# A change to a kernel

A Trainium2 kernel in Tile for eight cores. Each change is traced through the code before it is run; then its result is given, and at the end why.

## The inputs

From the reference program:

~~~python
kernel_name = 'mk_conv_preact_d2_conv_nchw128_7b6f99'
~~~

The reference program's inputs, by name, type and shape, before any split over the cores:

~~~text
x: bfloat16 [16, 128, 64, 64]
L0_conv_w_is: bfloat16 [512, 128]
L0_conv_b_is: bfloat16 [512]
L0_conv_w_ss: bfloat16 [512, 128, 2]
L0_conv_b_ss: bfloat16 [512]
L1_conv_pre_w: bfloat16 [4, 128]
L1_conv_pre_b: bfloat16 [4]
L1_conv_q_weights: bfloat16 [2, 4, 3]
L1_conv_post_w: bfloat16 [128, 4]
L1_conv_post_b: bfloat16 [128]
~~~

## The kernel

This version passes the check below. Lines that stand in the diff are not repeated here, as marked.

~~~python
import math
import ml_dtypes
import numpy as np
import concourse.bass as bass
from concourse import mybir
from concourse.libnrt import PhysicalAddress, get_dma_mask_from_physical, logical_to_physical_core_id
BF = mybir.dt.bfloat16
F32 = mybir.dt.float32
# ... lines 9 to 21 stand in the diff
    return {"x": (("core_a", "core_b", "hbm"), None, None, None)}
def _bit(i, w):
    return (i >> (3 - w)) & 1
def _cnot_perm(r):
    perm = []
    for i in range(16):
        b = [_bit(i, w) for w in range(4)]
        for w in range(4):
            if b[w]:
                b[(w + r) % 4] ^= 1
        perm.append(b[0] * 8 + b[1] * 4 + b[2] * 2 + b[3])
    return perm
def _consts():
    c1, c2 = _cnot_perm(1), _cnot_perm(2)
    inv1 = [0] * 16
    for i, v in enumerate(c1):
        inv1[v] = i
    coef = np.zeros((16, 2, 4, 16), np.float32)
    off = np.zeros((16, 2, 4, 16), np.float32)
    def ry(a, b):
        if a == b:
            return 0.5, math.pi / 2
        return (-0.5, 0.0) if a == 0 else (0.5, 0.0)
    for p in range(16):
        for j in range(16):
            for w in range(4):
                coef[p, 0, w, j], off[p, 0, w, j] = ry(_bit(inv1[p], w), _bit(j, w))
                coef[p, 1, w, j], off[p, 1, w, j] = ry(_bit(j, w), _bit(p, w))
    beta = np.zeros((16, 16, 24), np.float32)
    for p in range(16):
        for j in range(16):
            for w in range(4):
                beta[p, j, 12 + 3 * w] += 0.5 * (2 * _bit(p, w) - 1)
                beta[p, j, 3 * w + 2] += 0.5 * (2 * _bit(inv1[p], w) - 1)
                beta[p, j, 3 * w] += 0.5 * (2 * _bit(j, w) - 1)
    sgn = np.zeros((5, 128), np.float32)
    for k in range(128):
        i = k % 16
        for w in range(4):
            sgn[w, k] = 1 - 2 * _bit(c2[i], w)
        sgn[4, k] = 1.0
    group = np.zeros((128, 128), np.float32)
    for a in range(128):
        group[a, a // 4 * 4:a // 4 * 4 + 4] = 0.25
    mask = np.zeros((128, 8), np.float32)
    for a in range(128):
        mask[a, a // 16] = 1.0
    gm = np.zeros((128, 4), np.float32)
    for a in range(128):
        gm[a, a // 32] = 1.0
    c128 = np.concatenate([group, mask, np.full((128, 1), -0.5, np.float32), gm], 1)
    c16 = np.concatenate([coef.reshape(16, -1) / (2 * math.pi), off.reshape(16, -1) / (2 * math.pi),
                          beta.reshape(16, -1) / (2 * math.pi)], 1).astype(np.float32)
    ind = np.zeros((128, 4, HW), np.float32)
    for r in range(8):
        g = r % 4
        ind[r, SLOTS.index(g)] = 1.0 if g == GATE_G else 0.5
    return c128, c16, sgn, ind.reshape(128, -1), np.concatenate([np.eye(128, dtype=np.float32) * v for v in (1.0, 0.5, 0.25)], 1)
def kernel(tc, ins, outs):
    nc = tc.nc
    out = outs[0]
    c128_np, c16_np, sgn_np, ind_np, eye_np = _consts()
    cst = dict(
        c128=nc.inline_tensor(c128_np, name="c128"), c16=nc.inline_tensor(c16_np, name="c16"),
        sgn=nc.inline_tensor(sgn_np, name="sgn"), ind=nc.inline_tensor(ind_np.astype(ml_dtypes.bfloat16), name="ind"),
        eye=nc.inline_tensor(eye_np.astype(ml_dtypes.bfloat16), name="eye"))
    with tc.sbuf_pool(name="sb", bufs=1) as pool, tc.psum_pool(name="ps", bufs=1) as pp:
        land = [pool.tile([128, 7, NPIX], BF, name=f"land{b}") for b in range(2)]
        with tc.collective(replica_groups=[list(range(8))], shared_outs=[l[:] for l in land], sems=2 * NP) as cc:
            k = _Kernel(tc, nc, ins, pool, pp, cst)
            k.load()
            k.run()
            k.tail(0)
            k.finish_recurrence()
            _send(tc, nc, cc, out, k.xn[0], land[0], 0)
            k.tail(1)
            _send(tc, nc, cc, out, k.xn[1], land[1], 1)
def _send(tc, nc, cc, out, ob, land, b):
    def phys(base, r, node):
        return PhysicalAddress.from_phys(logical_to_physical_core_id(base + r, node), node_id=node)
    flat = [out[i].rearrange("c h w -> c (h w)") for i in range(16)]
    for arm in tc.SwitchCoreId([mybir.EngineType.Pool, mybir.EngineType.SP], n=256):
        r = arm.logical % 8
        base = arm.logical - r
        node = arm.node_id_4
        if r:
            p0 = phys(base, 0, node)
            m = get_dma_mask_from_physical(arm.pa.phys, p0.phys)
            for k in range(NP):
                s = slice(k * PW, (k + 1) * PW)
                cc.remote_dma(land[:, r - 1, s], ob[:, s], remote_sem=cc.sems[b * NP + k],
                              pid=p0.pnc, routing_id=p0.rid, dma_engine_mask=m)
        else:
            if b == 0:
                cc.wait_entry_barrier(synchronizes=[land[:]])
            tot = sum(bin(get_dma_mask_from_physical(phys(base, s, node).phys, arm.pa.phys)).count("1") for s in range(1, 8))
            for k in range(NP):
                s = slice(k * PW, (k + 1) * PW)
                nc.sync.dma_start(out=flat[b][:, s], in_=ob[:, s])
            for k in range(NP):
                s = slice(k * PW, (k + 1) * PW)
                cc.wait_inc(cc.sems[b * NP + k], tot, acquire=[land[:, :, s]])
                for q in range(7):
                    nc.sync.dma_start(out=flat[2 * (q + 1) + b][:, s], in_=land[:, q, s])
def _span(t):
    lo, hi = max(0, t - 63), min(63, t)
# ... lines 128 to 133 stand in the diff
        self.V, self.A, self.G, self.T = nc.vector, nc.scalar, nc.gpsimd, nc.tensor
        sbt = self.sbt
        self.xs = [sbt(f"xs{b}", [128, NPIX], BF) for b in range(2)]
        self.xn = [sbt(f"xn{b}", [128, NPIX], BF) for b in range(2)]
        self.hb = [sbt(f"hb{b}", [128, 66 * PIT], BF) for b in range(2)]
        self.bank = [[pp.tile([128, 512], F32, name=f"bk{b}{k}") for k in range(4)] for b in range(2)]
        self.F = [self.bank[b][0][:, 0:HW] for b in range(2)]
        self.IG = [self.bank[b][1][:, 0:2 * HW].rearrange("p (g r) -> p g r", g=2) for b in range(2)]
        self.O = [self.bank[b][2][:, 0:HW] for b in range(2)]
        self.E = [self.bank[b][3][:, 0:2 * HW].rearrange("p (g r) -> p g r", g=2) for b in range(2)]
        self.tf = [sbt(f"tf{b}", [128, HW]) for b in range(2)]
        self.tig = [sbt(f"tig{b}", [128, 2, HW]) for b in range(2)]
        self.to = [sbt(f"to{b}", [128, HW]) for b in range(2)]
        self.u = [sbt(f"u{b}", [128, HW]) for b in range(2)]
        self.tt = [sbt(f"tt{b}", [128, HW]) for b in range(2)]
        self.th = [sbt(f"th{b}", [128, HW]) for b in range(2)]
        self.st = [sbt(f"st{b}", [128, 16, 6]) for b in range(2)]
        self.st2 = [sbt(f"st2{b}", [128, 17, 6]) for b in range(2)]
        self.mv = [None, None]
    def sbt(self, name, shape, dt=F32):
        return self.pool.tile(shape, dt, name=name)
    def load(self):
        nc, ins, sbt, cst, G, V = self.nc, self.ins, self.sbt, self.cst, self.G, self.V
        x = ins["x"]
        ld = nc.sync.dma_start
        self.A.preload_act_table_set("silu_and_others")
# ... lines 160 to 165 stand in the diff
        self.gmat, self.mask, self.mhalf, self.gm = c128[:, 0:128], c128[:, 128:136], c128[:, 136:137], c128[:, 137:141]
        load_x(0, (3072, 4096))
        eyes = sbt("eye_s", [128, 3, 128], BF)
        ld(out=eyes[:].rearrange("p a b -> p (a b)"), in_=cst["eye"][:])
        self.eye, self.eye2, self.eye4 = (eyes[:, k, :] for k in range(3))
        self.wis_n = sbt("wis_n", [128, 4, 128], BF)
        ld(out=self.wis_n[:], in_=ins["L0_conv_w_is"].rearrange("(g o) i -> o g i", g=4))
        self.brow = sbt("brow", [128, 128], BF)
        V.memset(self.brow[:], 0.0)
        ld(out=self.brow[0:4, :], in_=ins["L0_conv_b_is"].rearrange("(g o) -> g o", g=4))
        ld(out=self.brow[4:8, :], in_=ins["L0_conv_b_ss"].rearrange("(g o) -> g o", g=4))
        self.wss_n = sbt("wss_n", [128, 4, 256], BF)
        ld(out=self.wss_n[:], in_=ins["L0_conv_w_ss"].rearrange("(g o) i k -> o g (i k)", g=4))
        self.ind = sbt("ind_s", [128, 4, HW], BF)
        ld(out=self.ind[:].rearrange("p a b -> p (a b)"), in_=cst["ind"][:])
        load_x(1, (0, 1024, 2048, 3072, 4096))
        for b in range(2):
            V.memset(self.hb[b][:, 0:PIT], 0.0)
            V.memset(self.hb[b][:, 0:65 * PIT].rearrange("p (r w) -> p r w", w=PIT)[:, :, 0:1], 0.0)
            V.memset(self.E[b], 0.0)
        self.ones = sbt("ones", [128, 128], BF)
# ... lines 187 to 205 stand in the diff
    def act_sums(self, b, o, n, acc):
        A = self.A
# ... lines 208 to 231 stand in the diff
    def double_piece(self, b, k):
        s = slice(k * 1024, (k + 1) * 1024)
        self.V.tensor_scalar(out=self.xs[b][:, s], in0=self.xs[b][:, s], scalar1=2.0, scalar2=None, op0=ALU.mult)
    def yadd(self, eng, b, r, n):
        hv = self.hb[b][:, (r + 1) * PIT:(r + n + 1) * PIT].rearrange("p (r w) -> p r w", w=PIT)[:, :, 1:PIT]
# ... lines 237 to 253 stand in the diff
            return
        lo, hi, n = _span(t)
        L = slice(lo, hi + 1)
        left = _dg(self.hb[b], (lo + 1) * PIT + (t - lo), n, PIT - 1)
        above = _dg(self.hb[b], lo * PIT + (t - lo) + 1, n, PIT - 1)
        for g, dst, last in ((GATE_F, self.F[b][:, L], True), (GATE_I, self.IG[b][:, 0, L], False),
                             (GATE_G, self.IG[b][:, 1, L], True), (GATE_O, self.O[b][:, L], True)):
            T.matmul(dst, lhsT=self.wss[:, 0, g, :], rhs=above, start=False, stop=False)
            T.matmul(dst, lhsT=self.wss[:, 1, g, :], rhs=left, start=False, stop=last)
    def gate_f(self, b, t):
        lo, hi, n = _span(t)
        L = slice(lo, hi + 1)
        self.A.activation(out=self.tf[b][:, L], in_=self.F[b][:, L], func=ACTF.Tanh)
    def gate_ig(self, b, t):
        lo, hi, n = _span(t)
        L = slice(lo, hi + 1)
        self.A.activation(out=self.tig[b][:, :, L], in_=self.IG[b][:, :, L], func=ACTF.Tanh)
    def gate_o(self, b, t):
        lo, hi, n = _span(t)
        L = slice(lo, hi + 1)
        self.A.activation(out=self.to[b][:, L], in_=self.O[b][:, L], func=ACTF.Tanh)
    def cell_u(self, b, t):
        lo, hi, n = _span(t)
        L = slice(lo, hi + 1)
        self.V.scalar_tensor_tensor(out=self.u[b][:, L], in0=self.tf[b][:, L], scalar=1.0, in1=self.E[b][:, t % 2, L], op0=ALU.add, op1=ALU.mult)
    def cell_t(self, b, t):
        lo, hi, n = _span(t)
        L = slice(lo, hi + 1)
        self.V.scalar_tensor_tensor(out=self.tt[b][:, L], in0=self.tig[b][:, 0, L], scalar=1.0, in1=self.tig[b][:, 1, L], op0=ALU.add, op1=ALU.mult)
    def cell_e(self, b, t):
        lo, hi, n = _span(t)
        L = slice(lo, hi + 1)
        self.V.scalar_tensor_tensor(out=self.E[b][:, (t + 1) % 2, L], in0=self.u[b][:, L], scalar=0.5, in1=self.tt[b][:, L], op0=ALU.mult, op1=ALU.add)
    def cell_th(self, b, t):
        lo, hi, n = _span(t)
        L = slice(lo, hi + 1)
        self.A.activation(out=self.th[b][:, L], in_=self.E[b][:, (t + 1) % 2, L], func=ACTF.Tanh, scale=0.5)
    def cell_h(self, b, t):
        lo, hi, n = _span(t)
        L = slice(lo, hi + 1)
        hout = _dg(self.hb[b], (lo + 1) * PIT + (t - lo) + 1, n, PIT - 1)
        self.V.scalar_tensor_tensor(out=hout, in0=self.to[b][:, L], scalar=1.0, in1=self.th[b][:, L], op0=ALU.add, op1=ALU.mult)
# ... lines 296 to 303 stand in the diff
            self._weights(0)
            self.mv[0] = self.stats_finish(self.st[0][:, 0:12, :], self.bank[0][3][:, 256:258], "n1_0", 1e-5, acc, 0.75)
# ... lines 306 to 404 stand in the diff
        if part == 0:
            self.wis = sbt("wis", [128, 4, 128], BF)
            self.wss = sbt("wss", [128, 2, 4, 128], BF)
            for g in range(4):
                T.matmul(pt[0][:, g, :], lhsT=self.wis_n[:, g, :], rhs=self.eye if g == GATE_G else self.eye2, start=True, stop=True)
            A.copy(out=self.wis[:], in_=pt[0])
            return
        for k in range(2):
            for g in range(4):
                T.matmul(pt[1 + k][:, g, :], lhsT=self.wss_n[:, g, :].rearrange("p (i k) -> p i k", k=2)[:, :, k],
                         rhs=self.eye2 if g == GATE_G else self.eye4, start=True, stop=True)
            A.copy(out=self.wss[:, k], in_=pt[1 + k])
    def _quantum_steps(self):
        V, A, G, T, sbt = self.V, self.A, self.G, self.T, self.sbt
        c16, bank = self.c16, self.bank
        self.prewT = sbt("prewT", [128, 4])
        self.gpost = sbt("gpost", [128, 4, 128], BF)
        gpS = sbt("gpS", [128, 128])
        self.pb8 = sbt("pb8", [128, 2, 4])
        self.ublk = [sbt(f"ublk{h}", [128, 128], BF) for h in range(2)]
        qw = sbt("qw", [16, 24])
        ang = sbt("ang", [16, 160])
        angk = sbt("angk", [16, 160])
        bt = sbt("bt", [16, 16, 24])
        sn = sbt("sn", [16, 160])
        kk = sbt("kk", [16, 2, 2, 16])
        wk = sbt("wk", [16, 2, 16])
        wrep = sbt("wrep", [16, 2, 8, 16])
        wc = [sbt(f"wc{c}", [16, 16]) for c in range(2)]
# ... lines 434 to 485 stand in the diff
        y = self.xs[b]
        self.yadd(V, b, 63, 1)
        self.stats_piece(self.st2, b, 16, 63 * HW, HW)
        nm, rs = self.stats_finish(self.st2[b][:], B[3][:, 256:258], f"n2_{b}", 4e-5)
        pm = sbt(f"pm{b}", [128, 2, 4])
        prew8 = self.prewT[:].unsqueeze(1).to_broadcast([128, 2, 4])
        V.tensor_scalar(out=pm[:], in0=prew8, scalar1=nm[:], scalar2=None, op0=ALU.mult)
        pwb = sbt(f"pwb{b}", [128, 2, 4], BF)
        V.tensor_scalar(out=pwb[:], in0=prew8, scalar1=rs[:], scalar2=None, op0=ALU.mult)
        nb = sbt(f"nb{b}", [128, 2, 4], BF)
        V.scalar_tensor_tensor(out=nb[:], in0=pm[:], scalar=rs[:], in1=self.pb8[:], op0=ALU.mult, op1=ALU.add)
        qk = sbt(f"qk{b}", [128, 32, 2, 4])
        sc = sbt(f"sc{b}", [128, 32, 2, 4])
        ab = sbt(f"ab{b}", [128, 2, 32, 2, 2])
        s16 = sbt(f"s16_{b}", [128, 32, 4, 4], BF)
        sTs = sbt(f"sTs{b}", [128, 4, 128], BF)
        P = sbt(f"P{b}", [128, 4, 2, 128], BF)
        nbf = nb[:].rearrange("p c w -> p (c w)").unsqueeze(1)
        def angles(bk, lo, hi):
            n = hi - lo
            xq = bk[:, 0:8 * n].rearrange("p (n e) -> p n e", e=8)
            T.matmul(bk[:, 0:8 * n], lhsT=self.eye, rhs=self.zero[:, 0:8 * n], start=True, stop=False)
            for k in range(n):
                T.matmul(xq[:, k], lhsT=y[:, (lo + k) * 128:(lo + k + 1) * 128], rhs=pwb[:], start=False, stop=False)
            T.matmul(xq, lhsT=self.ones[:], rhs=nbf.to_broadcast([128, n, 8]), start=False, stop=True)
            xv = xq.rearrange("p n (c w) -> p n c w", c=2)
            V.tensor_scalar(out=qk[:, lo:hi], in0=xv, scalar1=MAGIC, scalar2=None, op0=ALU.add)
            V.scalar_tensor_tensor(out=qk[:, lo:hi], in0=qk[:, lo:hi], scalar=MAGIC, in1=xv, op0=ALU.subtract, op1=ALU.subtract)
            A.activation(out=sc[:, lo:hi], in_=qk[:, lo:hi], func=ACTF.Sin, scale=-TWO_PI)
        def kron(lo, hi):
            n = hi - lo
            scv = sc[:, lo:hi]
            for e in range(2):
                V.tensor_tensor(out=ab[:, e, lo:hi], in0=scv[:, :, :, 2 * e:2 * e + 1].to_broadcast([128, n, 2, 2]),
                                in1=scv[:, :, :, 2 * e + 1].unsqueeze(2).to_broadcast([128, n, 2, 2]), op=ALU.mult)
        def state(j):
            J = slice(8 * j, 8 * j + 8)
            abv = ab[:, :, J].rearrange("p e n c d -> p e n (c d)")
            V.tensor_tensor(out=s16[:, J], in0=abv[:, 0].unsqueeze(3).to_broadcast([128, 8, 4, 4]),
                            in1=abv[:, 1].unsqueeze(2).to_broadcast([128, 8, 4, 4]), op=ALU.mult)
            sT = B[2][:].bitcast(BF)[:, 0:128]
            T.transpose(sT, s16[:, J].rearrange("p a c d -> p (a c d)"), self.eye)
            A.copy(out=sTs[:, j], in_=sT)
        def prob(j):
            psi = B[1][:, 0:256].rearrange("p (h n) -> p h n", h=2)
            for h in range(2):
                T.matmul(psi[:, h], lhsT=self.ublk[h][:], rhs=sTs[:, j], start=True, stop=True)
            A.activation(out=P[:, j], in_=psi, func=ACTF.Square)
        def post(j):
            s0, s1 = slice(j * 1024, j * 1024 + 512), slice(j * 1024 + 512, j * 1024 + 1024)
            fo0, fo1 = B[3][:], B[0][:]
            for m in range(4):
                T.matmul(fo0[:, m * 128:(m + 1) * 128], lhsT=self.gpost[:, m, :], rhs=P[:, j, 0, :], start=True, stop=True)
            for m in range(4):
                T.matmul(fo1[:, m * 128:(m + 1) * 128], lhsT=self.gpost[:, m, :], rhs=P[:, j, 1, :], start=False, stop=m == 3)
            V.scalar_tensor_tensor(out=self.xn[b][:, s0], in0=y[:, s0], scalar=0.5, in1=fo0, op0=ALU.mult, op1=ALU.add)
            A.copy(out=self.xn[b][:, s1], in_=fo1)
        def post_y(j):
            T.matmul(B[0][:], lhsT=self.eye2, rhs=y[:, j * 1024 + 512:j * 1024 + 1024], start=True, stop=False)
        angles(B[0], 0, 8)
        angles(B[1], 8, 32)
        kron(0, 8)
        state(0)
        post_y(0)
        kron(8, 32)
        prob(0)
        state(1)
        post(0)
        for j in range(1, 4):
            post_y(j)
            prob(j)
            if j < 3:
                state(j + 1)
            post(j)
~~~

## The check

Each version is built for the chip and then run in the instruction-level simulator with its race detector on. The run must end, and the outputs must be finite and agree with the reference within bounds. A version can fail by a data race, a semaphore race, a deadlock, NaN or inf, wrong values, a read of memory that it has not written, or a refusal by the build. The simulator fills memory that was never written with NaN and refuses most reads of bytes that still belong to an earlier tile. Tile gives a tile its slot at its first write; tiles of one tag take their slots in the order in which the code first writes them, while other ready work may be reordered; a deadlock over slots is found when the kernel is built.

## Change 1, to the kernel above

~~~diff
--- before.py
+++ after.py
@@ -9,13 +9,13 @@
 ALU = mybir.AluOpType
 ACTF = mybir.ActivationFunctionType
 MAGIC = 12582912.0
+XB = 2000
 TWO_PI = 6.283185
 HW = 64
 NPIX = HW * HW
 PIT = HW + 1
 NP = 4
 PW = NPIX // NP
-LAG = 8
 GATE_O, GATE_F, GATE_I, GATE_G = 0, 1, 2, 3
 SLOTS = (GATE_F, GATE_I, GATE_G, GATE_O)
 def input_shard_spec():
@@ -128,6 +128,27 @@
     return lo, hi, hi - lo + 1
 def _dg(ap, start, n, step):
     return ap[:, start:start + (n - 1) * step + 1:step]
+class _Sched:
+    def __init__(self, t0, pad):
+        self.busy = {e: [] for e in ("P", "A", "V", "G")}
+        self.ops = []
+        self.t0, self.pad = t0, pad
+    def put(self, eng, ready, dur, fn, pad=None):
+        pad = self.pad if pad is None else pad
+        t = max(ready, self.t0)
+        iv = self.busy[eng]
+        k = 0
+        for k, (a, b) in enumerate(iv):
+            if t + dur + pad <= a:
+                break
+            t = max(t, b)
+        else:
+            k = len(iv)
+        iv.insert(k, (t, t + dur))
+        self.ops.append((t, len(self.ops), fn))
+        return t + dur
+    def order(self):
+        return [(t, fn) for t, _, fn in sorted(self.ops, key=lambda o: o[:2])]
 class _Kernel:
     def __init__(self, tc, nc, ins, pool, pp, cst):
         self.tc, self.nc, self.ins, self.pool, self.pp, self.cst = tc, nc, ins, pool, pp, cst
@@ -160,6 +181,19 @@
         def load_x(b, cuts):
             for lo, hi in zip(cuts, cuts[1:]):
                 ld(out=self.xs[b][:, lo:hi], in_=x[b].rearrange("c h w -> c (h w)")[:, lo:hi])
+        self.qwb = sbt("qwb", [16, 24], BF)
+        G.dma_start(out=self.qwb[:], in_=ins["L1_conv_q_weights"].rearrange("l w c -> (l w c)").partition_broadcast(16))
+        self.c16 = sbt("c16s", [16, 128 + 128 + 384])
+        G.dma_start(out=self.c16[:], in_=cst["c16"][:])
+        self.prew = sbt("prew", [4, 128], BF)
+        G.dma_start(out=self.prew[:], in_=ins["L1_conv_pre_w"][:, :])
+        self.preb = sbt("preb", [128, 4], BF)
+        G.dma_start(out=self.preb[:], in_=ins["L1_conv_pre_b"][:].partition_broadcast(128))
+        self.postn = sbt("postn", [128, 5], BF)
+        G.dma_start(out=self.postn[:, 0:4], in_=ins["L1_conv_post_w"][:, :])
+        G.dma_start(out=self.postn[:, 4:5], in_=ins["L1_conv_post_b"].rearrange("(o a) -> o a", a=1))
+        self.sgn = sbt("sgn_s", [5, 128])
+        G.dma_start(out=self.sgn[:], in_=cst["sgn"][:])
         load_x(0, (0, 512, 1024, 2048, 3072))
         c128 = sbt("c128s", [128, 141])
         ld(out=c128[:], in_=cst["c128"][:])
@@ -187,19 +221,6 @@
         G.memset(self.ones[:], 1.0)
         self.zero = sbt("zero", [128, 192], BF)
         G.memset(self.zero[:], 0.0)
-        self.qwb = sbt("qwb", [16, 24], BF)
-        ld(out=self.qwb[:], in_=ins["L1_conv_q_weights"].rearrange("l w c -> (l w c)").partition_broadcast(16))
-        self.c16 = sbt("c16s", [16, 128 + 128 + 384])
-        ld(out=self.c16[:], in_=cst["c16"][:])
-        self.prew = sbt("prew", [4, 128], BF)
-        ld(out=self.prew[:], in_=ins["L1_conv_pre_w"][:, :])
-        self.preb = sbt("preb", [128, 4], BF)
-        ld(out=self.preb[:], in_=ins["L1_conv_pre_b"][:].partition_broadcast(128))
-        self.postn = sbt("postn", [128, 5], BF)
-        ld(out=self.postn[:, 0:4], in_=ins["L1_conv_post_w"][:, :])
-        ld(out=self.postn[:, 4:5], in_=ins["L1_conv_post_b"].rearrange("(o a) -> o a", a=1))
-        self.sgn = sbt("sgn_s", [5, 128])
-        ld(out=self.sgn[:], in_=cst["sgn"][:])
     def stats_piece(self, st, b, k, o=None, n=256):
         o = k * 256 if o is None else o
         self.V.bn_stats(out=st[b][:, k, :], in_=self.xs[b][:, o:o + n])
@@ -208,24 +229,33 @@
         junk = self.sbt(f"junk{b}_{o}", [128, n], BF)
         for k, (f, sc) in enumerate(((ACTF.Identity, 1.0 / (NPIX - n)), (ACTF.Square, (NPIX - n) ** -0.5))):
             A.activation(out=junk[:], in_=self.xs[b][:, o:o + n], func=f, scale=sc, accum_out=acc[:, k:k + 1])
-    def stats_finish(self, st, ps, name, eps, acc=None, frac=1.0):
+    def stats_stages(self, st, ps, name, eps, acc=None, frac=1.0):
         V, T, sbt = self.V, self.T, self.sbt
-        mv = sbt(name + "_mv", [128, 2])
-        V.bn_aggr(out=mv[:], in_=st)
-        V.scalar_tensor_tensor(out=mv[:, 1:2], in0=mv[:, 0:1], scalar=mv[:, 0:1], in1=mv[:, 1:2], op0=ALU.mult, op1=ALU.add)
-        if acc is not None:
-            T.matmul(ps, lhsT=self.gmat, rhs=acc[:], start=True, stop=False)
-        T.matmul(ps, lhsT=self.gmat, rhs=mv[:], start=acc is None, stop=True)
-        n2 = sbt(name + "_n2", [128, 1])
-        ee = sbt(name + "_ee", [128, 1])
-        nm = sbt(name + "_nmean", [128, 1])
-        V.tensor_scalar(out=n2[:], in0=ps[:, 0:1], scalar1=-frac * frac, scalar2=None, op0=ALU.mult)
-        V.tensor_scalar(out=ee[:], in0=ps[:, 1:2], scalar1=frac, scalar2=eps, op0=ALU.mult, op1=ALU.add)
-        V.scalar_tensor_tensor(out=ee[:], in0=n2[:], scalar=ps[:, 0:1], in1=ee[:], op0=ALU.mult, op1=ALU.add)
-        rs = sbt(name + "_rstd", [128, 1])
-        self.G.tensor_tensor(out=rs[:], in0=ee[:], in1=self.mhalf, op=ALU.pow)
-        V.tensor_scalar(out=nm[:], in0=ps[:, 0:1], scalar1=-frac, scalar2=None, op0=ALU.mult)
-        return nm, rs
+        mv, n2, ee = sbt(name + "_mv", [128, 2]), sbt(name + "_n2", [128, 1]), sbt(name + "_ee", [128, 1])
+        nm, rs = sbt(name + "_nmean", [128, 1]), sbt(name + "_rstd", [128, 1])
+        def mm():
+            if acc is not None:
+                T.matmul(ps, lhsT=self.gmat, rhs=acc[:], start=True, stop=False)
+            T.matmul(ps, lhsT=self.gmat, rhs=mv[:], start=acc is None, stop=True)
+        def moments():
+            V.tensor_scalar(out=n2[:], in0=ps[:, 0:1], scalar1=-frac * frac, scalar2=None, op0=ALU.mult)
+            V.tensor_scalar(out=ee[:], in0=ps[:, 1:2], scalar1=frac, scalar2=eps, op0=ALU.mult, op1=ALU.add)
+        return (nm, rs), [
+            ("V", 175, 127, lambda: V.bn_aggr(out=mv[:], in_=st)),
+            ("V", 130, 149, lambda: V.scalar_tensor_tensor(out=mv[:, 1:2], in0=mv[:, 0:1], scalar=mv[:, 0:1],
+                                                           in1=mv[:, 1:2], op0=ALU.mult, op1=ALU.add)),
+            ("P", 426, 197, mm),
+            ("V", 130, 127, moments),
+            ("V", 130, 150, lambda: V.scalar_tensor_tensor(out=ee[:], in0=n2[:], scalar=ps[:, 0:1], in1=ee[:],
+                                                           op0=ALU.mult, op1=ALU.add)),
+            ("G", 505, 80, lambda: self.G.tensor_tensor(out=rs[:], in0=ee[:], in1=self.mhalf, op=ALU.pow)),
+            ("V", 65, 127, lambda: V.tensor_scalar(out=nm[:], in0=ps[:, 0:1], scalar1=-frac, scalar2=None, op0=ALU.mult)),
+        ]
+    def stats_finish(self, *a, **k):
+        mv, stages = self.stats_stages(*a, **k)
+        for st in stages:
+            st[3]()
+        return mv
     def norm(self, b, lo, hi):
         nm, rs = self.mv[b]
         self.V.tensor_scalar(out=self.xn[b][:, lo:hi], in0=self.xs[b][:, lo:hi], scalar1=nm[:], scalar2=rs[:], op0=ALU.add, op1=ALU.mult)
@@ -237,17 +267,24 @@
         xv = self.xs[b][:, r * HW:(r + n) * HW].rearrange("p (r w) -> p r w", w=HW)
         eng.tensor_tensor(out=xv, in0=xv, in1=hv, op=ALU.add)
     def pre(self, b, t):
+        for part in "fgo":
+            self.pre_part(b, t, part)
+    def pre_part(self, b, t, part):
         T = self.T
         lo, hi, n = _span(t)
         L = slice(lo, hi + 1)
         xd = _dg(self.xn[b], t + 63 * lo, n, 63)
-        T.matmul(self.F[b][:, L], lhsT=self.brow[:], rhs=self.ind[:, 0, 0:n], start=True, stop=False)
-        T.matmul(self.F[b][:, L], lhsT=self.wis[:, GATE_F, :], rhs=xd, start=False, stop=t == 0)
-        T.matmul(self.IG[b][:, :, L], lhsT=self.brow[:], rhs=self.ind[:, 1:3, 0:n], start=True, stop=False)
-        T.matmul(self.IG[b][:, 0, L], lhsT=self.wis[:, GATE_I, :], rhs=xd, start=False, stop=False)
-        T.matmul(self.IG[b][:, 1, L], lhsT=self.wis[:, GATE_G, :], rhs=xd, start=False, stop=t == 0)
-        T.matmul(self.O[b][:, L], lhsT=self.brow[:], rhs=self.ind[:, 3, 0:n], start=True, stop=False)
-        T.matmul(self.O[b][:, L], lhsT=self.wis[:, GATE_O, :], rhs=xd, start=False, stop=t == 0)
+        last = t == 0
+        if part == "f":
+            T.matmul(self.F[b][:, L], lhsT=self.brow[:], rhs=self.ind[:, 0, 0:n], start=True, stop=False)
+            T.matmul(self.F[b][:, L], lhsT=self.wis[:, GATE_F, :], rhs=xd, start=False, stop=last)
+        elif part == "g":
+            T.matmul(self.IG[b][:, :, L], lhsT=self.brow[:], rhs=self.ind[:, 1:3, 0:n], start=True, stop=False)
+            T.matmul(self.IG[b][:, 0, L], lhsT=self.wis[:, GATE_I, :], rhs=xd, start=False, stop=False)
+            T.matmul(self.IG[b][:, 1, L], lhsT=self.wis[:, GATE_G, :], rhs=xd, start=False, stop=last)
+        else:
+            T.matmul(self.O[b][:, L], lhsT=self.brow[:], rhs=self.ind[:, 3, 0:n], start=True, stop=False)
+            T.matmul(self.O[b][:, L], lhsT=self.wis[:, GATE_O, :], rhs=xd, start=False, stop=last)
     def crit(self, b, t):
         T = self.T
         if t == 0:
@@ -296,8 +333,10 @@
     def run(self):
         tc, V, A, G, T, sbt = self.tc, self.V, self.A, self.G, self.T, self.sbt
         ET = mybir.EngineType
-        with tc.manual_schedule(engines={ET.PE, ET.Activation, ET.DVE}):
+        with tc.manual_schedule(engines={ET.PE, ET.Activation, ET.DVE, ET.Pool}):
+            self._plan()
             acc = sbt("acc", [128, 2])
+            self.q_head()
             self.act_sums(0, 1024, 1024, acc)
             for k, o in enumerate((0, 1, 2, 3, 8, 9, 10, 11, 12, 13, 14, 15)):
                 self.stats_piece(self.st, 0, k, o * 256)
@@ -306,99 +345,94 @@
             self._weights(1)
             self.norm(0, 0, 128)
             self.pre(0, 0)
-            after_h = {t: [] for t in range(127)}
-            mid = {t: [] for t in range(127)}
-            after_h[0].append(lambda: self.norm(0, 128, 1024))
-            for k in range(1, 4):
-                after_h[k].append(lambda k=k: self.norm(0, k * 1024, (k + 1) * 1024))
-            k = 0
-            for t in range(1, 8):
-                dst = [mid[t]] + ([after_h[t]] if t < 4 else [after_h[t]] * 2)
-                for d in dst:
-                    if k < 16:
-                        d.append(lambda k=k: self.stats_piece(self.st, 1, k))
-                        k += 1
-            assert k == 16
-            def fin():
-                self.mv[1] = self.stats_finish(self.st[1][:, 0:16, :], self.bank[1][3][:, 256:258], "n1_1", 1e-5)
-                self.norm(1, 0, 256)
-            after_h[7].append(fin)
-            after_h[9].append(lambda: self.norm(1, 256, 1024))
-            for k in range(1, 4):
-                after_h[9 + k].append(lambda k=k: self.norm(1, k * 1024, (k + 1) * 1024))
+            for t, fn in self.plan:
+                if t < self.a_end:
+                    fn()
+    def _plan(self):
+        V, A, G = self.V, self.A, self.G
+        S = _Sched(0, 15)
+        MM = 0.513
+        def step(b, t, c, pad):
+            n = _span(t)[2]
+            m = max(26, MM * n)
+            act, act2, dve = (61 + n) / 1.2, (61 + 2 * n) / 1.2, (66 + n) / 0.96
+            if t:
+                e = S.put("P", max(c["h"] + 149, c["pre"]), 8 * m, lambda: self.crit(b, t), pad)
+            else:
+                e = c["pre"]
+            s = e - 8 * m
+            f = S.put("A", s + m + MM * n + 197, act, lambda: self.gate_f(b, t), pad)
+            g = S.put("A", max(f, s + 5 * m + MM * n + 197), act2, lambda: self.gate_ig(b, t), pad)
+            o = S.put("A", max(g, s + 7 * m + MM * n + 197), act, lambda: self.gate_o(b, t), pad)
+            u = S.put("V", max(f + 152, c["e"] + 127), dve, lambda: self.cell_u(b, t), pad)
+            x = S.put("V", max(u, g + 152), dve, lambda: self.cell_t(b, t), pad)
+            ee = S.put("V", max(u, x) + 127, dve, lambda: self.cell_e(b, t), pad)
+            th = S.put("A", ee + 135, act, lambda: self.cell_th(b, t), pad)
+            h = S.put("V", max(th, o) + 152, dve, lambda: self.cell_h(b, t), pad)
+            p = 0
+            if t < 126:
+                n = _span(t + 1)[2]
+                m = max(26, MM * n)
+                p = S.put("P", f + 174, 2 * m, lambda: self.pre_part(b, t + 1, "f"), pad)
+                p = S.put("P", max(p, g + 174), 2 * m + max(26, 2 * MM * n), lambda: self.pre_part(b, t + 1, "g"), pad)
+                p = S.put("P", max(p, o + 174), 2 * m, lambda: self.pre_part(b, t + 1, "o"), pad)
+            return {"h": h, "e": ee, "pre": p}
+        def chain(stages, t):
+            for eng, dur, lat, fn in stages:
+                t = S.put(eng, t, dur, fn) + lat
+            return t
+        c = {"h": 0, "e": 0, "pre": 200}
+        hA = []
+        for t in range(127):
+            c = step(0, t, c, 0)
+            hA.append(c["h"])
+        self.a_end = hA[126] - 1
+        S.put("V", 0, 420, lambda: self.norm(0, 128, 1024))
+        for k in range(1, 4):
+            S.put("V", 500 * k, 460, lambda k=k: self.norm(0, k * 1024, (k + 1) * 1024))
+        for k in range(15):
+            t = S.put("G", hA[66 + 4 * k] + 150, 623, lambda k=k: self.yadd(G, 0, 4 * k, 4))
+            S.put("V", t + 120, 335, lambda k=k: self.stats_piece(self.st2, 0, k))
+        t = S.put("G", hA[125] + 150, 503, lambda: self.yadd(G, 0, 60, 3))
+        q = self._quantum_steps()
+        t = 0
+        for eng, dur, lat, fn in q:
+            t = S.put(eng, t, dur, fn) + lat
+        t = 0
+        for k in range(16):
+            t = S.put("V", XB + (k // 4) * 800, 335, lambda k=k: self.stats_piece(self.st, 1, k))
+        self.mv[1], stages = self.stats_stages(self.st[1][:, 0:16, :], self.bank[1][3][:, 256:258], "n1_1", 1e-5)
+        t = chain(stages, t + 127)
+        t = S.put("V", t, 180, lambda: self.norm(1, 0, 128)) + 150
+        c = {"h": 0, "e": 0, "pre": S.put("P", t, 210, lambda: self.pre(1, 0))}
+        tn = S.put("V", t, 420, lambda: self.norm(1, 128, 1024))
+        for k in range(1, 4):
+            tn = S.put("V", tn + 400, 460, lambda k=k: self.norm(1, k * 1024, (k + 1) * 1024))
+        hB = []
+        for t in range(127):
+            c = step(1, t, c, 15)
+            hB.append(c["h"])
+        for b in range(2):
             for k in range(4):
-                mid[14 + k].append(lambda k=k: self.double_piece(0, k))
-                mid[18 + k].append(lambda k=k: self.double_piece(1, k))
-            q = self._quantum_steps()
-            for k, f in enumerate(q):
-                mid[1 + k].append(f)
-            for k in range(15):
-                mid[66 + 4 * k + 2].append(lambda k=k: self.stats_piece(self.st2, 0, k))
-                t1 = 66 + 4 * k + LAG + 2
-                if t1 < 127:
-                    mid[t1].append(lambda k=k: self.stats_piece(self.st2, 1, k))
-                    self.b_rows = k + 1
-            mid[126].append(lambda: self.stats_piece(self.st2, 0, 15, 60 * HW, 3 * HW))
-            for t in range(127):
-                s = t - LAG
-                self.crit(0, t)
-                if s >= 0:
-                    self.pre(1, s)
-                    self.crit(1, s)
-                self.gate_f(0, t)
-                self.gate_ig(0, t)
-                self.gate_o(0, t)
-                if t < 126:
-                    self.pre(0, t + 1)
-                self.cell_u(0, t)
-                self.cell_t(0, t)
-                self.cell_e(0, t)
-                if s >= 0:
-                    self.gate_f(1, s)
-                    self.gate_ig(1, s)
-                self.cell_th(0, t)
-                if s >= 0:
-                    self.gate_o(1, s)
-                    self.cell_u(1, s)
-                    self.cell_t(1, s)
-                if s < 0:
-                    for f in mid[t]:
-                        f()
-                self.cell_h(0, t)
-                if s < 0:
-                    for f in after_h[t]:
-                        f()
-                else:
-                    self.cell_e(1, s)
-                    for f in mid[t] + after_h[t]:
-                        f()
-                    self.cell_th(1, s)
-                    self.cell_h(1, s)
-                if t >= 66 and (t - 66) % 4 == 0 and t < 126:
-                    self.yadd(G, 0, t - 66, 4)
-                if t == 125:
-                    self.yadd(G, 0, 60, 3)
-                if s >= 66 and (s - 66) % 4 == 0 and (s - 66) // 4 < self.b_rows:
-                    self.yadd(G, 1, s - 66, 4)
+                S.put("V", 30000 + 3000 * k, 400, lambda b=b, k=k: self.double_piece(b, k))
+        for k in range(15):
+            if hB[66 + 4 * k] + 1500 > self.a_end:
+                break
+            t = S.put("G", hB[66 + 4 * k] + 150, 623, lambda k=k: self.yadd(G, 1, 4 * k, 4))
+            S.put("V", t + 120, 335, lambda k=k: self.stats_piece(self.st2, 1, k))
+            self.b_rows = k + 1
+        self.hB = hB
+        self.plan = S.order()
     def finish_recurrence(self):
-        for s in range(127 - LAG, 127):
-            self.pre(1, s)
-            self.crit(1, s)
-            self.gate_f(1, s)
-            self.gate_ig(1, s)
-            self.gate_o(1, s)
-            self.cell_u(1, s)
-            self.cell_t(1, s)
-            self.cell_e(1, s)
-            self.cell_th(1, s)
-            self.cell_h(1, s)
-            while self.b_rows < 15 and 66 + 4 * self.b_rows <= s:
-                self.yadd(self.V, 1, 4 * self.b_rows, 4)
-                self.stats_piece(self.st2, 1, self.b_rows)
-                self.b_rows += 1
-            if s == 125:
-                self.yadd(self.V, 1, 60, 3)
-                self.stats_piece(self.st2, 1, 15, 60 * HW, 3 * HW)
+        for t, fn in self.plan:
+            if t >= self.a_end:
+                fn()
+                while self.b_rows < 15 and self.hB[66 + 4 * self.b_rows] <= t:
+                    self.yadd(self.V, 1, 4 * self.b_rows, 4)
+                    self.stats_piece(self.st2, 1, self.b_rows)
+                    self.b_rows += 1
+        self.yadd(self.V, 1, 60, 3)
+        self.stats_piece(self.st2, 1, 15, 60 * HW, 3 * HW)
     def _weights(self, part):
         A, T, sbt = self.A, self.T, self.sbt
         pt = [self.bank[1][k][:].rearrange("p (g o) -> p g o", g=4) for k in range(3)]
@@ -434,52 +468,61 @@
         up = bank[1][0][:, 0:32].rearrange("p (c i) -> p c i", c=2)
         upS = sbt("upS", [128, 2, 16])
         postT = sbt("postT", [5, 128])
-        def s0():
+        t8 = ang[:, 0:128].rearrange("p (a j) -> p a j", j=16)
+        theta = qw[:].rearrange("p (a c) -> p a c", c=3)[:, :, 1:2].to_broadcast([16, 8, 16])
+        misc = bank[1][1][:].bitcast(BF)
+        gp = bank[1][2][:, 0:128]
+        sv = sn[:, 0:128].rearrange("p (l w j) -> p l w j", l=2, w=4)
+        def g0():
             G.tensor_copy(out=qw[:], in_=self.qwb[:])
-            t8 = ang[:, 0:128].rearrange("p (a j) -> p a j", j=16)
-            theta = qw[:].rearrange("p (a c) -> p a c", c=3)[:, :, 1:2].to_broadcast([16, 8, 16])
             G.tensor_tensor(out=t8, in0=theta, in1=c16[:, 0:128].rearrange("p (a j) -> p a j", j=16), op=ALU.mult)
             G.tensor_tensor(out=ang[:, 0:128], in0=ang[:, 0:128], in1=c16[:, 128:256], op=ALU.add)
             G.tensor_tensor(out=bt[:], in0=qw[:].unsqueeze(1).to_broadcast([16, 16, 24]),
                             in1=c16[:, 256:640].rearrange("p (j k) -> p j k", k=24), op=ALU.mult)
-            misc = bank[1][1][:].bitcast(BF)
+        def p0():
             T.transpose(misc[0:5, 0:128], self.postn[:], self.eye)
+            T.transpose(misc[:, 128:132], self.prew[:], self.eye[0:4, 0:4])
+        def a0():
             A.copy(out=postT[:], in_=misc[0:5, 0:128])
-            T.transpose(misc[:, 128:132], self.prew[:], self.eye[0:4, 0:4])
             A.mul(out=self.prewT[:], in_=misc[:, 128:132], mul=0.25)
-        def s1():
-            gp = bank[1][2][:, 0:128]
+        def p1():
             T.matmul(gp, lhsT=self.sgn[:], rhs=postT[:], start=True, stop=True)
+        def a1():
             A.copy(out=gpS[:], in_=gp)
-            G.tensor_tensor(out=self.gpost[:], in0=gpS[:].unsqueeze(1).to_broadcast([128, 4, 128]),
-                            in1=self.gm.unsqueeze(2).to_broadcast([128, 4, 128]), op=ALU.mult)
-            G.tensor_scalar(out=self.pb8[:, 1, :], in0=self.preb[:], scalar1=1.0 / 512, scalar2=None, op0=ALU.mult)
-            G.tensor_scalar(out=self.pb8[:, 0, :], in0=self.pb8[:, 1, :], scalar1=0.25 / 128, scalar2=None, op0=ALU.add)
+        def v1():
             V.tensor_reduce(out=ang[:, 128:144], in_=bt[:], axis=mybir.AxisListType.X, op=ALU.add)
+        def g1():
             G.tensor_scalar(out=ang[:, 144:160], in0=ang[:, 128:144], scalar1=0.25, scalar2=None, op0=ALU.add)
             G.tensor_scalar(out=angk[:], in0=ang[:], scalar1=MAGIC, scalar2=None, op0=ALU.add)
             G.tensor_scalar(out=angk[:], in0=angk[:], scalar1=MAGIC, scalar2=None, op0=ALU.subtract)
             G.tensor_tensor(out=ang[:], in0=ang[:], in1=angk[:], op=ALU.subtract)
-        def s2():
+        def a2():
             A.activation(out=sn[:], in_=ang[:], func=ACTF.Sin, scale=TWO_PI)
-            sv = sn[:, 0:128].rearrange("p (l w j) -> p l w j", l=2, w=4)
+        def g2():
             G.tensor_tensor(out=kk[:], in0=sv[:, :, 0:2, :], in1=sv[:, :, 2:4, :], op=ALU.mult)
             G.tensor_tensor(out=wk[:], in0=kk[:, :, 0, :], in1=kk[:, :, 1, :], op=ALU.mult)
             for c, o in ((0, 144), (1, 128)):
                 G.tensor_tensor(out=wc[c][:], in0=wk[:, 0, :], in1=sn[:, o:o + 16], op=ALU.mult)
                 G.tensor_copy(out=wrep[:, c], in_=wc[c][:].unsqueeze(1).to_broadcast([16, 8, 16]))
-        def s3():
+        def p3():
             for c in range(2):
                 T.matmul(up[:, c, :], lhsT=wrep[:, c].rearrange("p a j -> p (a j)"), rhs=wk[:, 1, :], start=True, stop=True)
+        def a3():
             A.copy(out=upS[:], in_=up)
+        def g3():
             for h in range(2):
                 for c in range(2):
                     G.tensor_tensor(out=self.ublk[h][:].rearrange("p (m c i) -> p m c i", m=4, c=2)[:, :, c, :],
                                     in0=upS[:, c, :].unsqueeze(1).to_broadcast([128, 4, 16]),
                                     in1=self.mask[:, 4 * h:4 * h + 4].unsqueeze(2).to_broadcast([128, 4, 16]), op=ALU.mult)
-        def nop():
-            pass
-        return [s0, s1, nop, s2, nop, s3]
+            G.tensor_tensor(out=self.gpost[:], in0=gpS[:].unsqueeze(1).to_broadcast([128, 4, 128]),
+                            in1=self.gm.unsqueeze(2).to_broadcast([128, 4, 128]), op=ALU.mult)
+            G.tensor_scalar(out=self.pb8[:, 1, :], in0=self.preb[:], scalar1=1.0 / 512, scalar2=None, op0=ALU.mult)
+            G.tensor_scalar(out=self.pb8[:, 0, :], in0=self.pb8[:, 1, :], scalar1=0.25 / 128, scalar2=None, op0=ALU.add)
+        self.q_head = g0
+        return [("P", 110, 197, p0), ("A", 210, 180, a0), ("P", 430, 197, p1), ("A", 160, 160, a1), ("V", 480, 150, v1),
+                ("G", 1900, 200, g1), ("A", 230, 200, a2), ("G", 1700, 200, g2), ("P", 500, 200, p3), ("A", 100, 200, a3),
+                ("G", 3500, 100, g3)]
     def tail(self, b):
         V, A, T, sbt = self.V, self.A, self.T, self.sbt
         B = self.bank[b]
~~~

### Trace

1. The diff, in order.
 - Constants: `XB = 2000` arrives and `LAG` goes.
 - `_Sched`: a greedy planner for engines P, A, V and G. It touches no chip memory.
 - `load`: eight small loads (`qwb`, `c16`, `prew`, `preb`, `postn` twice, `sgn`) move from `nc.sync` to `G.dma_start`, earlier in the code.
 - `stats_finish` is split into `stats_stages`, with the same tiles and the same `ps` columns.
 - `pre` is split into `pre_part` f/g/o, on banks 0, 1 and 2 of each b.
 - `run`: Pool joins `manual_schedule`, `_plan()` builds the order, and the mid/after_h loops go.
 - `_plan` places both recurrences, the norms, statistics, yadds, doublings and quantum stages.
 - `finish_recurrence` runs the plan from `a_end` on.
 - `_quantum_steps` is cut into stages, with `self.q_head = g0`.

2. Loads. Each destination keeps its name and dtype, and a plain DMA may be issued from GpSimd, since the Trainium skill ties only transposing DMAs to SP and ACT. `q_head` reads `qwb` and `c16` after both writes in code, so Tile orders it. `eye`, `mask` and `gm` are bound in `load`, before `run`. This closes.

3. `_Sched.put`. `t = max(ready, t0)` is advanced past occupied intervals, so an operation never starts before its ready time. `order` sorts by t, then by insertion. Inside one chain, every consumer is therefore emitted after its producer. Across unlinked chains only the numbers protect the order, so those are tested next.

4. Question: does `norm(0, 128, 1024)` come before `pre_part(0, 2, "f")`, the first reader of pixel 128? Step 0 has e=200, m=26, s=-8. Gate f runs 215 to 267, u 419 to 489, x 524 to 594, ee 721 to 791, h 1130 to 1200. The norm needs 435 with its pad. Gap 0 to 419 is too short, and so is 791 to 1130. After h the next V entry is u of step 1, near 1777, so the norm lies at 1200 to 1620. Step 1's f ends near 1626, and the pre part starts near 1799. The order holds. The later norms take the gaps after h of steps 1, 2 and 3, while pixel 1024 is first read for step 16.

5. Question: do the quantum stages leave bank 1 before chain B? p0 is at 0, a0 at 424, p1 at 814, a1 near 1783, v1 in the gap after h of step 4 (about 6700), g1 to about 9200, g2 to about 11500, then p3 and a3 near 11700 to 12500, g3 to about 16200. `pre(1, 0)` needs the 16 pieces of `st[1]` first. A piece needs 350: one fits per gap after h from step 5, and from n=15 a second fits between ee and h. The last falls near 24800 in step 17. The statistics chain ends near 28000, and `pre(1, 0)` is near 28505. Bank 1 is free by then.

6. Question: can `double_piece(1, k)` precede `norm(1, ...)`, which needs undoubled `xs[1]`? The norms fall near 29627 to 30047, 31113 to 31573, 32604 to 33064 and 34102 to 34562. The doublings are ready at 30000, 33000, 36000 and 39000. The first cannot start at 30000, because V is held until 30047; the others start after their norms end. The margin is thin, but the order holds. The doublings of b=0 must precede `yadd(G, 0, ...)` at `hA[66]`, about 100000; tens of steps lie between, and the phase of the two chains drifts, so 415-wide gaps should occur.

7. Pool operands. g1, g2 and g3 read `ang`, `sn`, `upS`, `gpS`: all SBUF. The PSUM results pass through `A.copy` first, so the rule that GpSimd has no PSUM access is kept.

8. Statistics of y for b=0: who writes each slot of `st2[0]`, shape `[128, 17, 6]`? The reader is `self.stats_finish(self.st2[b][:], B[3][:, 256:258], f"n2_{b}", 4e-5)` in `tail`, over all 17 slots.
 - Slots 0 to 14: `for k in range(15)`, each yadd followed by `self.stats_piece(self.st2, 0, k)`. First trip k=0 at `hA[66]`, middle k=7 at `hA[94]`, last k=14 at `hA[122]`.
 - Slot 16: `self.stats_piece(self.st2, b, 16, 63 * HW, HW)` in `tail`.
 - Slot 15: the removed line was `mid[126].append(lambda: self.stats_piece(self.st2, 0, 15, 60 * HW, 3 * HW))`. The new plan has `t = S.put("G", hA[125] + 150, 503, lambda: self.yadd(G, 0, 60, 3))`, and the next line is `q = self._quantum_steps()`. The returned t is then overwritten by `t = 0`. No statistics operation follows.

9. Could another line fill slot 15 for b=0? `finish_recurrence` ends with `self.stats_piece(self.st2, 1, 15, 60 * HW, 3 * HW)`, which is b=1 only. `tail(0)` runs before it and writes only slot 16. `load` memsets `brow`, `hb`, `E`, `ones` and `zero`, never `st2`. So 6 floats per partition at `st2[0][:, 15, :]` are unwritten on every schedule.

10. Effect. `sb` has bufs=1 and `st2` has a name of its own, so those bytes belong to no earlier tile; they hold the NaN fill. `bn_aggr` folds NaN into `n2_0_mv`, the `gmat` matmul spreads it to `nm` and `rs`, then to `pwb`, the angles, P and `xn[0]`.

11. Remaining place: b=1. The planned loop stops at `a_end` and sets `b_rows`; the while loop continues to 15 with `self.V`, then rows 60 to 62 and slot 15. Complete.

12. Weighing. The missing slot is certain and met as soon as `tail(0)` aggregates. The thin order in step 6 holds by its numbers. An unwritten read is the cause; since the simulator fills such bytes with NaN and refuses only those of an earlier tile, the forecast is that NaN is what shows, with a flagged unwritten read as the nearest alternative.

Verdict before the run: it produces NaN or inf (chance of passing: 3 in 100).

### Result

The version read memory that it had not written, or went out of bounds.

~~~text
concourse.bass_interp.WorkerFailure: Worker process crashed during simulation: 1 (exit code 1), 2 (exit code 1), 3 (exit code 1), 4 (exit code 1), 5 (exit code 1), 6 (exit code 1), 7 (exit code 1), 8 (exit code 1)
Worker 1 raised RuntimeError: Attempt to read data for sbuf tensor st20_133 (id: 28) accessed memory that's partially uninitialized
(The other workers' errors are in this exception's `raised`, and on stderr.)
~~~

## Trying a fix

Steps 8 and 9 found this fault. The message names `st20_133`, the tile `st20`, which is `st2[0]`; "partially uninitialized" fits 16 written slots of 17. Slot 15 needs its `stats_piece` after the Pool `yadd` and planned before `a_end`, because `tail(0)` precedes `finish_recurrence` in the code.

~~~diff
--- before.py
+++ after.py
@@ -395,4 +395,5 @@
             S.put("V", t + 120, 335, lambda k=k: self.stats_piece(self.st2, 0, k))
         t = S.put("G", hA[125] + 150, 503, lambda: self.yadd(G, 0, 60, 3))
+        S.put("V", t + 120, 270, lambda: self.stats_piece(self.st2, 0, 15, 60 * HW, 3 * HW))
         q = self._quantum_steps()
         t = 0
~~~

Counted from `hA[125]`, the piece is ready at 773. Step 126 holds V from about 878 to 948 and from 1287 to 1357, so 270 plus the pad of 15 fits at 948, before `a_end` at about 1356. It is then emitted in `run`, and all 17 slots are written. It could shift later planned V operations slightly. The remaining risk is a hidden order fault, chiefly a doubling of b=0 that finds no gap before its first `yadd`. Chance of passing: 86 in 100.

The patched version passed the check.

The run confirms that slot 15 of `st2[0]` was the missing write; the patched version was not run on a chip. The patch cures the fault, since rows 60 to 62 now enter the statistics. It gives up no part of the change and keeps the last `yadd` on Pool. The piece could also stand in `tail`, for b=0 only, before `stats_finish`. The numbers of the forecast hold to within about one unit: the last `cell_h` is planned from 1286 to 1356 after `hA[125]`, so `a_end` is near 1355.

## Why change 1 failed

The deciding rule is that a VectorE read of an SBUF tile, such as that of `bn_aggr` here, may not take in bytes that were never written, even in a tile with its own name. It comes from the check and the message. Before the change, the `mid[126]` line filled slot 15 inside `run`, after the Pool `yadd` of rows 60 to 62 and before `tail(0)`.

A chip would be harmed too, by the code: 192 pixels per partition lack their statistics, and leftover bytes are aggregated in their place (not run).

The trace in hindsight. The verdict's cause was right; steps 8 and 9 decided it.

Two steps were false on how it surfaces. Step 12: "refuses only those of an earlier tile". The message shows a refusal of never-written bytes in a tile with its own name. Step 10: "`bn_aggr` folds NaN into `n2_0_mv`". The run stopped at the read of `st2`, so no NaN travelled on. A third slip did not bear on the verdict: step 1 counts "eight small loads", but the diff moves seven (`qwb`, `c16`, `prew`, `preb`, two for `postn`, `sgn`).

Two recounted times in steps 4 and 5 agree with the code: h of step 0 at 1129 to 1199, sixteenth piece in step 17. Step 6 rested on a guess, "415-wide gaps should occur"; the patched version keeps those lines and passes. The result shows that this read of partly unwritten SBUF bytes was refused at the read itself.

To carry over. When a hand-placed schedule is rewritten as a planner, match each removed statistics call to its new one, slot by slot, the odd last piece included, against the reader that takes the whole tile.
